# A change to a kernel

A Trainium2 kernel in raw Bass. Each change is traced through the code before it is run; then its result is given, and at the end why.

## The inputs

The reference program's inputs, by name, type and shape:

~~~text
x: float32 [1250, 768]
src: int32 [41250]
dst: int32 [41250]
L0_gnn_W_fc: float32 [64, 64]
L0_gnn_attn_l: float32 [12, 64]
L0_gnn_attn_r: float32 [12, 64]
L0_gnn_W_res: float32 [64, 64]
L0_mix_w_qkv: float32 [768, 2304]
L0_mix_w_proj: float32 [768, 768]
L0_mix_b_proj: float32 [768]
L0_ffn_Wg: float32 [3, 768]
L0_ffn_W1: float32 [3, 768, 384]
L0_ffn_b1: float32 [3, 384]
L0_ffn_W2: float32 [3, 384, 768]
L0_ffn_b2: float32 [3, 768]
L1_gnn_W: float32 [768, 768]
L1_gnn_b: float32 [768]
L1_mix_W_qkv: float32 [768, 2304]
L1_mix_b_qkv: float32 [2304]
L1_mix_W_proj: float32 [768, 768]
L1_mix_b_proj: float32 [768]
L1_ffn_ln1_g: float32 [768]
L1_ffn_ln1_b: float32 [768]
L1_ffn_qkv_w: float32 [768, 2304]
L1_ffn_qkv_b: float32 [2304]
L1_ffn_proj_w: float32 [768, 768]
L1_ffn_proj_b: float32 [768]
L1_ffn_ln2_g: float32 [768]
L1_ffn_ln2_b: float32 [768]
L1_ffn_gate_w: float32 [768, 8]
L1_ffn_w1: float32 [8, 768, 384]
L1_ffn_b1: float32 [8, 384]
L1_ffn_w2: float32 [8, 384, 768]
L1_ffn_b2: float32 [8, 768]
~~~

## The kernel

This version passes the check below. Parts that the changes do not touch are left out, as marked.

~~~python
from contextlib import ExitStack
import concourse.bass as bass
from concourse import mybir
F32 = mybir.dt.float32
F16 = mybir.dt.float16
F32R = mybir.dt.float32r
BF16 = mybir.dt.bfloat16
I32 = mybir.dt.int32
ALU = mybir.AluOpType
ACT = mybir.ActivationFunctionType
AX_X = mybir.AxisListType.X
P = 128
N = 1250
D = 768
KT = D // P
TT = 125
NT = N // TT
H = 12
E = 41250
# ... lines 20 to 23 left out
BIG = 3.0e38
# ... lines 25 to 48 left out
def stage_adjacency(nc, g, src, dst):
    g.new_stage()
    with ExitStack() as c:
# ... lines 52 to 64 left out
        before = g.sb(c, "before", [NT, NT], F32)
# ... lines 66 to 69 left out
        SLOTS = 2
# ... lines 71 to 82 left out
        used = g.sem("adj_onehots_used")
# ... lines 84 to 91 left out
        with nc.Block() as block:
# ... lines 93 to 99 left out
            def _(pool):
# ... lines 101 to 111 left out
                with pool.Fori(0, NT) as b:
                    pool.wait_ge(staged_s, b + 1)
                    pool.sem_inc(mask_turn, 1)
                    pool.tensor_scalar(no_edge_row, staged[:, :], 0.5, -BIG, ALU.is_lt, ALU.mult).then_inc(masked_s, 1)
                    pool.wait_ge(masked_s, b + 2)
                    pool.tensor_copy(g.no_edge[:, bass.ds(b, 1)].squeeze(1), no_edge_row).then_inc(mask_kept, 1)
                    pool.wait_ge(mask_kept, b + 1)
            @block.vector
            def _(dve):
# ... lines 121 to 138 left out
                dve.scalar_tensor_tensor(out=touches[:, :], in0=range_rows[:, 1], scalar=block_lo[:, 0:1],
                                         in1=touches[:, :], op0=ALU.is_ge, op1=ALU.mult).then_inc(vec, 1)
                dve.wait_ge(vec, 9)
                dve.tensor_tensor(range_rows[:, :, :], tile_idf[:, :, :], wide(touches[:, :], 2), ALU.mult).then_inc(vec, 1)
# ... lines 143 to 145 left out
                dve.tensor_scalar(first_last[:, 2:3], first_last[:, 1:2], -1.0, float(ES), ALU.mult, ALU.add).then_inc(cnt, 1)
# ... lines 147 to 160 left out
                dve.sem_inc(used, SLOTS)
                with dve.Fori(0, NT) as b:
# ... lines 163 to 165 left out
                    with dve.Fori(lo, hi) as i:
                        t = nc.s_assert_within(dve.snap(i + shift), 0, ES - 1)
                        slot = dve.snap(i % SLOTS)
                        dve.wait_ge(used, i + 1)
# ... lines 170 to 190 left out
            def _(pe):
# ... lines 192 to 205 left out
                with pe.Fori(0, NT) as b:
# ... lines 207 to 212 left out
                    with pe.Fori(lo, hi) as i:
# ... lines 214 to 220 left out
                        op.then_inc(used, 1)
# ... lines 222 to 262 left out
def stage_store(nc, g, out, add=None):
# ... lines 264 to 302 left out
def stage_norm(nc, g, name, src, dst, gamma=None, beta=None, acc=None):
    g.new_stage()
    with ExitStack() as c:
# ... lines 306 to 322 left out
        with nc.Block() as block:
            if gamma is not None:
# ... lines 325 to 329 left out
            def _(pe):
# ... lines 331 to 335 left out
                for n, (c0, w) in enumerate(CHUNKS):
                    total(n, lambda k: src[:, k, c0:c0 + w], n, summed)
# ... lines 338 to 341 left out
            def _(act):
                def to_mean(n):
# ... lines 344 to 347 left out
                    act.activation(mean[:, n % 2, 0:w], ps[n][:, 0:w], ACT.Copy, scale=1.0 / D).then_inc(meaned, 1)
                def to_square(n):
# ... lines 350 to 353 left out
                    act.activation(square[:, n % 2, :, 0:w], dst[:, :, c0:c0 + w], ACT.Square).then_inc(squared, 1)
                def to_std(n):
# ... lines 356 to 359 left out
                    act.activation(std[:, n % 2, 0:w], ps[3 + n][:, 0:w], ACT.Sqrt, bias=g.eps5[:, 0:1],
                                   scale=1.0 / D).then_inc(rooted, 1)
# ... lines 362 to 369 left out
                if gamma is not None:
                    act.wait_ge(gb_loaded, 32)
                    act.wait_ge(scaled, n_ch)
                    for k in range(KT):
                        act.activation(dst[:, k, :], dst[:, k, :], ACT.Identity, bias=gb[:, 1, k:k + 1], scale=gb[:, 0, k:k + 1])
            @block.vector
            def _(dve):
                if acc is not None:
                    dve.tensor_tensor(acc[:, :, :], acc[:, :, :], src[:, :, :], ALU.add).then_inc(acc_added, 1)
                    dve.wait_ge(acc_added, 1)
                for n, (c0, w) in enumerate(CHUNKS):
                    dve.wait_ge(meaned, n + 1)
                    dve.tensor_tensor(dst[:, :, c0:c0 + w], src[:, :, c0:c0 + w], wide(mean[:, n % 2, 0:w], KT),
                                      ALU.subtract).then_inc(centred, 1)
                for n, (c0, w) in enumerate(CHUNKS):
# ... lines 385 to 390 left out
                    dve.tensor_tensor(dst[:, :, c0:c0 + w], dst[:, :, c0:c0 + w], wide(rstd[:, n % 2, 0:w], KT),
                                      ALU.mult).then_inc(scaled, 1)
def stage_gat_project(nc, g, W):
    g.new_stage()
    with ExitStack() as c:
# ... lines 396 to 415 left out
        with nc.Block() as block:
# ... lines 417 to 421 left out
            def _(sp):
                sp.wait_ge(cleared, 2)
                for n, w in enumerate((W["L0_gnn_W_fc"], W["L0_gnn_W_res"])):
                    for h in range(2):
                        sp.dma_start(w_rows[64 * h:64 * h + 64, n, 64 * h:64 * h + 64], w).then_inc(loaded, 16)
                for n, a in enumerate((W["L0_gnn_attn_l"], W["L0_gnn_attn_r"])):
                    sp.dma_start(attn_rows[:, n], a.rearrange("(p h) e -> p (h e)", h=2)).then_inc(loaded, 16)
                sp.dma_start(g.counts_dram, g.counts_T[:, :, :]).then_inc(spilled, 16)
# ... lines 430 to 434 left out
            def _(pe):
# ... lines 436 to 445 left out
                for t in range(NT):
                    if t >= 3:
                        pe.wait_ge(ft_kept, t - 2)
                    for k in range(KT):
                        op = pe.matmul(ps[2 * (t % 3) + k // 3][0:TT, (k % 3) * (P + 4):(k % 3 + 1) * (P + 4)],
                                       g.y_T[:, k, t * TT:(t + 1) * TT], rhs[:, k], start=True, stop=True)
                    op.then_inc(projected, 1)
                for t in range(NT):
# ... lines 454 to 456 left out
                    pe.transpose(ps[6 + t % 2][0:H, 0:TT], g.a_cols[:, t, 0], g.ident[0:TT, 0:TT]).then_inc(a_turned, 1)
            @block.vector
            def _(dve):
# ... lines 460 to 470 left out
                for t in range(NT):
                    dve.wait_ge(projected, t + 1)
                    for h in range(2):
                        part = ps[2 * (t % 3) + h][0:TT, 0:3 * (P + 4)].rearrange("p (k j) -> p k j", k=3)
                        for n in range(2):
                            op = dve.tensor_copy(g.a_cols[:, t, n, 6 * h:6 * h + 6].rearrange("p (k j) -> p k j", k=3),
# ... lines 477 to 489 left out
def stage_gat_rows(nc, g):
    g.new_stage()
    with ExitStack() as c:
# ... lines 493 to 501 left out
        with nc.Block() as block:
# ... lines 503 to 508 left out
            def _(dve):
                a1, a2 = g.a_cols[:, :, 0], g.a_cols[:, :, 1]
                dve.tensor_tensor(e_sum[:, :, :], a2, g.a1_max[:, :, :], ALU.add).then_inc(chain, 1)
                dve.wait_ge(chain, 1)
                dve.scalar_tensor_tensor(out=e_max[:, :, :], in0=e_sum[:, :, :], scalar=0.2, in1=e_sum[:, :, :],
                                         op0=ALU.mult, op1=ALU.max).then_inc(chain, 1)
                dve.wait_ge(chain, 2)
                dve.tensor_tensor(uv[:, :, 0], a2, e_max[:, :, :], ALU.subtract).then_inc(chain, 1)
                dve.scalar_tensor_tensor(out=uv[:, :, 1], in0=a2, scalar=0.2, in1=e_max[:, :, :],
                                         op0=ALU.mult, op1=ALU.subtract).then_inc(chain, 1)
                dve.tensor_scalar(g.a1_fifth[:, :, :], a1, 0.2, None, ALU.mult).then_inc(chain, 1)
# ... lines 520 to 527 left out
                        pe.wait_ge(row_kept, t - 1)
                    pe.transpose(ps[t % 2][0:2 * H, 0:TT], uv[:, t].rearrange("p n h -> p (n h)"),
                                 g.ident[0:TT, 0:TT]).then_inc(turned, 1)
def stage_gat_attend(nc, g):
# ... lines 532 to 539 stand in the diff
        v_wide = g.sb(c, "v_wide", [TT, 2, N], F32)
        ft_one = g.sb(c, "ft_one", [TT, 2, NT, P], F32)
        ring = g.sb(c, "gat_ring", [TT, SLOTS, N], F32)
        den = g.sb(c, "gat_den", [P, N], F32)
        agg = g.sb(c, "gat_agg", [P, N], F32)
# ... lines 545 to 556 stand in the diff
        inv_s = g.sem("gata_inverted")
        mean_s = g.sem("gata_normed")
        res_s = g.sem("gata_residual")
        res_added = g.sem("gata_residual_added")
# ... lines 561 to 569 left out
        with nc.Block() as block:
            @block.sync
            def _(sp):
                for h in range(2):
                    for wide_t, o in ((u_wide, 0), (v_wide, H)):
                        sp.dma_start(wide_t[:, h], g.uv_dram[h + o:h + o + 1, :].partition_broadcast(TT)).then_inc(uv_loaded[h], 16)
                with sp.Fori(1, KT) as p:
                    for h in range(2):
                        sp.wait_ge(high_s, n2 * p - n2 + NT * (h + 1))
                        for wide_t, o in ((u_wide, 0), (v_wide, H)):
                            sp.dma_start(wide_t[:, h], g.uv_dram[bass.ds(p * 2 + h + o, 1), :].partition_broadcast(TT)).then_inc(uv_loaded[h], 16)
            @block.gpsimd
            def _(pool):
                def wait(sem, value):
                    pool.wait_ge(sem, value)
                    pool.sem_inc(pool_turn, 1)
                def load_ft(p, h):
                    ftp = g.ft[:, :, bass.ds(p, 1), :].squeeze(2)
                    pool.tensor_copy(ft_one[:, h, :, own[h]], ftp[:, :, own[h]]).then_inc(ft_s, 1)
                def body(p, q):
                    for i in range(n2):
                        if i == 0:
                            wait(used, n2 * p + SLOTS)
                            load_ft(p, 1)
# ... lines 594 to 602 stand in the diff
                load_ft(0, 0)
                pairs(pool, body)
            @block.scalar
            def _(act):
                act.sem_inc(taken, 2)
                def lower(p, i):
                    h, j = i // NT, i % NT
# ... lines 610 to 616 stand in the diff
                    for n, (c0, w) in enumerate(CHUNKS):
                        act.activation(den[own[h], c0:c0 + w], ps[3 * h + n][other[h], 0:w], ACT.Copy)
                        op = act.activation(agg[own[h], c0:c0 + w], ps[3 * h + n][own[h], 0:w], ACT.Copy)
                    op.then_inc(taken, 1)
# ... lines 621 to 631 stand in the diff
                    take(p, 0)
                pairs(act, body)
                take(KT - 1, 1)
            @block.vector
            def _(dve):
                dve.sem_inc(used, SLOTS)
# ... lines 638 to 645 left out
                def norm(q):
                    dve.wait_ge(inv_s, 3 * q + 3)
                    dve.tensor_tensor(agg[:, :], agg[:, :], den[:, :], ALU.mult).then_inc(mean_s, 1)
# ... lines 649 to 653 left out
                def add(q):
                    dve.wait_ge(res_added, 3 * q + 4)
                    xq = g.x_T[:, bass.ds(q, 1), :].squeeze(1)
                    dve.scalar_tensor_tensor(out=xq, in0=agg[:, :], scalar=0.0, in1=xq, op0=ALU.max, op1=ALU.add).then_inc(added, 1)
                def body(p, q):
# ... lines 659 to 678 stand in the diff
                            if i == 11:
                                norm(q)
                            if i in (12, 14, 17):
                                add_residual(q, {12: 0, 14: 1, 17: 2}[i])
# ... lines 683 to 692 left out
            def _(pe):
                def residual(q, n):
                    c0, w = CHUNKS[n]
                    pe.wait_ge(res_added, 3 * q + (2 if n == 2 else 1))
                    pe.matmul(ps[6 + n % 2][:, 0:w], g.w_res[:, :], g.y_T[:, bass.ds(q, 1), c0:c0 + w].squeeze(1),
                              start=True, stop=True).then_inc(res_s, 1)
                def body(p, q):
                    for i in range(n2):
                        h, j = i // NT, i % NT
# ... lines 702 to 711 stand in the diff
                        op.then_inc(used, 1)
                        if q is not None and i in (2, 12):
                            for n in ((0, 1) if i == 2 else (2,)):
# ... lines 715 to 719 left out
def project_T(pe, banks, w, src):
    for k in range(KT):
        for n, (c0, wd) in enumerate(CHUNKS):
            op = pe.matmul(banks[n][:, 0:wd], w[:, k], src[:, k, c0:c0 + wd], start=(k == 0), stop=(k == KT - 1))
    return op
def stage_mix0(nc, g, w_qkv, src, o_T, spare):
    g.new_stage()
    with ExitStack() as c:
# ... lines 728 to 768 left out
        n2 = 2 * NT
        with nc.Block() as block:
            @block.sync
            def _(sp):
                with sp.Fori(0, KT) as p:
                    sp.wait_ge(w_used, p + 1)
                    for n in range(3):
                        sp.dma_start(w[:, :, n], w_qkv.rearrange("(k f) (n m) -> f k n m", f=P, n=3)[:, :, n, bass.ds(p * P, P)]).then_inc(loaded, 16)
                    for h in range(2):
                        sp.wait_ge(maxed, n2 * p + 1)
                        sp.dma_start(a1_wide[:, h], g.a1_dram[bass.ds(2 * p + h, 1), :].partition_broadcast(TT)).then_inc(wide_s[h], 16)
# ... lines 780 to 786 left out
            def _(pe):
                pe.wait_ge(ones_s, 1)
                with pe.Fori(0, KT) as p:
                    pe.wait_ge(loaded, 48 * p + 48)
                    pe.wait_ge(taken, 3 * p + 1)
                    project_T(pe, ps[0:3], w[:, :, 0], src).then_inc(projected, 1)
                    for t in range(NT):
                        for kk in range(KT):
                            op = pe.matmul(ps[3 + t // 2][0:TT, (t % 2) * 256:(t % 2) * 256 + 256],
                                           src[:, kk, t * TT:(t + 1) * TT], w[:, kk, 1:3, :],
# ... lines 797 to 823 left out
            def _(dve):
                with dve.Fori(0, KT) as p:
                    def most(k0, k1):
                        for i in range(k0, k1):
# ... lines 828 to 830 left out
                            dve.wait_ge(maxed, n2 * p + i + 1)
                            dve.sem_inc(max_turn, 1)
                            dve.tensor_tensor_reduce(masked[:, :], a1_wide[:, h], g.no_edge[:, b], 1.0, -BIG,
# ... lines 834 to 854 left out
                    for n in range(2):
                        dve.tensor_tensor(kv[:, n], ps[3][:, n * P:(n + 1) * P], g.pair_mask[:, :], ALU.mult).then_inc(kv_s, 1)
                    most(17, n2)
                    dve.wait_ge(maxed, n2 * p + n2 + 1)
                    dve.tensor_copy(g.a1_max[:, :, bass.ds(2 * p, 2)], pair_max[:, :, :]).then_inc(max_kept, 1)
# ... lines 860 to 862 left out
                    for n, (c0, wd) in enumerate(CHUNKS):
                        dve.wait_ge(inv_s, 3 * p + n + 1)
                        op = dve.tensor_tensor(o_T[:, bass.ds(p, 1), c0:c0 + wd].squeeze(1), q_low[:, c0:c0 + wd], inv[:, c0:c0 + wd], ALU.mult)
                    op.then_inc(done, 1)
# ... lines 867 to 873 stand in the diff
        bias_sb = g.sb(c, f"{name}_bias", [P, mt], F32)
        bias_x = g.sb(c, f"{name}_bias_x", [P, mt], F32)
        t_sb = g.sb(c, f"{name}_t", [P, N], F32) if add_to is not None else None
        loaded = [g.sem(f"{name}_w_loaded{i}") for i in range(2)]
        bias_loaded = g.sem(f"{name}_bias_loaded")
        bias_s = g.sem(f"{name}_bias_scaled")
        summed = g.sem(f"{name}_summed")
# ... lines 881 to 886 stand in the diff
            def _(sp):
                if expert is None:
                    w_of, b_of = w, bias
                else:
                    e = sp.value_load(expert, min_val=0, max_val=w.shape[0] - 1)
                    w_of = w[bass.ds(e, 1)].squeeze(0)
                    b_of = bias[bass.ds(e, 1)].squeeze(0)
# ... lines 894 to 896 left out
                for m in range(1, mt):
# ... lines 898 to 900 left out
                if refill is not None:
                    sp.dma_start(*refill).then_inc(refilled, 16)
                    sp.wait_ge(refilled, 16)
            @block.tensor
            def _(pe):
                for m in range(mt):
# ... lines 907 to 909 left out
                    for k in range(kt):
                        for n, (c0, wd) in enumerate(CHUNKS):
                            op = pe.matmul(ps[3 * (m % 2) + n][:, 0:wd], w_sb[:, m % 2, k], src[:, k, c0:c0 + wd],
                                           start=(k == 0), stop=(k == kt - 1))
                    op.then_inc(summed, 1)
            @block.scalar
            def _(act):
                act.wait_ge(bias_loaded, 16)
                act.activation(bias_x[:, :], bias_sb[:, :], ACT.Copy, scale=scale).then_inc(bias_s, 1)
                act.wait_ge(bias_s, 1)
                for m in range(mt):
                    act.wait_ge(summed, m + 1)
                    if add_to is not None and m >= 1:
                        act.wait_ge(added, m)
                    for n, (c0, wd) in enumerate(CHUNKS):
# ... lines 925 to 930 stand in the diff
                    for m in range(mt):
                        dve.wait_ge(taken, m + 1)
                        if times is None:
                            op = dve.tensor_tensor(add_to[:, m], add_to[:, m], t_sb[:, :], ALU.add)
                        else:
# ... lines 936 to 941 stand in the diff
    with ExitStack() as c:
        wg = g.sb(c, "choose_wg", [P, KT, NE], F32)
        mean = g.sb(c, "choose_mean", [P, KT], F32)
        mean_wide = g.sb(c, "choose_mean_wide", [P, KT, P], F32)
# ... lines 946 to 950 left out
        exp_s = g.sem("choose_exp")
# ... lines 952 to 955 left out
        with nc.Block() as block:
# ... lines 957 to 961 left out
            def _(dve):
# ... lines 963 to 967 left out
                step(dve.tensor_reduce(mean[:, :], src[:, :, :], AX_X, ALU.add))
                dve.tensor_scalar(mean_wide[:, :, :], mean[:, :].unsqueeze(2).broadcast_to([P, KT, P]), 1.0 / N, None,
                                  ALU.mult).then_inc(mean_s, 1)
                dve.wait_ge(logits, 1)
                dve.tensor_reduce(s[:, top], ps[0][:, 0:NE], AX_X, ALU.max, negate=True).then_inc(top_s, 1)
                dve.wait_ge(exp_s, 1)
                step(dve.reciprocal(s[:, inv], s[:, total]))
                step(dve.tensor_scalar(s[:, prob], s[:, exps], s[:, inv], None, ALU.mult))
# ... lines 976 to 979 left out
                step(dve.scalar_tensor_tensor(out=s[:, nof], in0=s[:, is2], scalar=2.0, in1=s[:, is1], op0=ALU.mult, op1=ALU.max))
                dve.tensor_copy(expert, s[:, nof])
            @block.scalar
            def _(act):
                act.wait_ge(top_s, 1)
                act.activation(s[:, exps], ps[0][:, 0:NE], ACT.Exp, bias=s[:, top], accum_out=s[:, total]).then_inc(exp_s, 1)
# ... lines 986 to 992 left out
def stage_gcn(nc, g, w_gcn, bias, src, x_T):
    g.new_stage()
    HALF = D // 2
    with ExitStack() as c:
# ... lines 997 to 1016 left out
        with nc.Block() as block:
            @block.sync
            def _(sp):
                for i in range(2):
                    sp.dma_start(w[:, i], w_gcn.rearrange("(k f) m -> f k m", f=P)[:, :, i * HALF:(i + 1) * HALF]).then_inc(loaded, 16)
                sp.dma_start(bias_sb[:, :], bias.rearrange("(m f) -> f m", f=P), allow_slow_non_contiguous=True).then_inc(loaded, 16)
            @block.tensor
            def _(pe):
                pe.wait_ge(looped, NT)
                for n, (c0, wd) in enumerate(CHUNKS):
                    for j in range(NT):
                        op = pe.matmul(ps[n][:, 0:wd], g.ones[0:TT, :], g.counts_T[:, j, c0:c0 + wd], start=(j == 0), stop=(j == NT - 1))
# ... lines 1029 to 1034 left out
                for i in range(2 * NT):
# ... lines 1036 to 1038 left out
                    for k in range(KT):
                        op = pe.matmul(ps[4 + i % 4][0:TT, 0:HALF], src[:, k, t * TT:(t + 1) * TT], w[:, i // NT, k],
# ... lines 1041 to 1043 left out
                for m in range(KT):
                    if m >= 2:
                        pe.wait_ge(scaled, m - 1)
                    for j in range(NT):
                        for n, (c0, wd) in enumerate(CHUNKS):
                            op = pe.matmul(ps[3 * (m % 2) + n][:, 0:wd], h[:, j, m * P:(m + 1) * P], g.counts_T[:, j, c0:c0 + wd],
# ... lines 1050 to 1052 left out
            def _(act):
# ... lines 1054 to 1057 left out
                for i in range(2 * NT):
                    t, half = i % NT, i // NT
                    act.wait_ge(projected, i + 1)
                    act.activation(h[:, t, half * HALF:(half + 1) * HALF], ps[4 + i % 4][0:TT, 0:HALF], ACT.Copy,
                                   scale=norm_cols[:, t:t + 1]).then_inc(h_s, 1)
            @block.vector
            def _(dve):
                for j in range(NT):
                    own = g.counts_T[:, j, j * TT:(j + 1) * TT]
# ... lines 1067 to 1074 left out
                for m in range(KT):
# ... lines 1076 to 1078 left out
                    for n, (c0, wd) in enumerate(CHUNKS):
                        op = dve.tensor_tensor(t_sb[:, m % 2, c0:c0 + wd], ps[3 * (m % 2) + n][:, 0:wd], norm[:, c0:c0 + wd], ALU.mult)
# ... lines 1081 to 1084 left out
def stage_mix1(nc, g, w_qkv, b_qkv, src, o_T):
    g.new_stage()
    EPS = 1e-6
    with ExitStack() as c:
# ... lines 1089 to 1137 left out
        with nc.Block() as block:
            @block.vector
            def _(dve):
                def keep_kv(p, b):
# ... lines 1142 to 1147 left out
                    dve.tensor_tensor(v_two[:, bass.ds(slot, 1), 2 * b:2 * b + 2].squeeze(1), kvb[:, :, 1], wide(bias_kv[:, 1], 2),
# ... lines 1149 to 1241 left out
            def _(sp):
                def load(sem, p, parts):
                    for n in parts:
                        sp.dma_start(w[:, :, n], w_qkv.rearrange("(k f) (n m) -> f k n m", f=P, n=3)[:, :, n, bass.ds(p * P, P)]).then_inc(sem, 16)
                def load_bias(p):
                    for n in range(2):
                        sp.dma_start(bias_kv[:, n], b_qkv.rearrange("(n m) -> n m", n=3)[n + 1:n + 2, bass.ds(p * P, P)].partition_broadcast(TT)).then_inc(kv_bias_loaded, 16)
# ... lines 1249 to 1264 left out
            def _(pe):
                def project_q(p):
                    pe.wait_ge(wq_loaded, 16 * p + 16)
                    project_T(pe, ps[0:3], w[:, :, 0], src).then_inc(q_projected, 1)
# ... lines 1269 to 1335 left out
            def _(act):
# ... lines 1337 to 1341 left out
                def body(p, more):
# ... lines 1343 to 1350 left out
                    for i, (c0, wd) in enumerate(CHUNKS):
                        act.wait_ge(pe_s, 15 * p + PE_OF[f"cons{i}"])
                        act.activation(alloc[:, c0:c0 + wd], ps[RING[i]][:, 0:wd], ACT.Sigmoid, bias=eps[:, 0:1]).then_inc(act_s, 1)
# ... lines 1354 to 1359 left out
def stage_attention(nc, g, w_qkv, b_qkv, src, o_T):
# ... lines 1361 to 1365 left out
    with ExitStack() as c:
# ... lines 1367 to 1407 left out
        with nc.Block() as block:
            @block.sync
            def _(sp):
                sp.dma_start(bias_qk[:, :, :], b_qkv[0:2 * D].rearrange("(n m f) -> f n m", f=P, n=2), allow_slow_non_contiguous=True).then_inc(bias_loaded, 16)
                with sp.Fori(0, KT) as p:
                    sp.wait_ge(w_used, p + 1)
                    for n in range(3):
                        sp.dma_start(w[:, :, n], w_qkv.rearrange("(k f) (n m) -> f k n m", f=P, n=3)[:, :, n, bass.ds(p * P, P)]).then_inc(loaded, 16)
                    sp.wait_ge(v_s, 3 * p + 1)
                    sp.dma_start(bias_v[:, :, :].rearrange("p h e -> p (h e)"),
                                 b_qkv.rearrange("(n m) -> n m", n=3)[2:3, bass.ds(p * P, P)].partition_broadcast(TT)).then_inc(v_bias_loaded, 16)
# ... lines 1419 to 1438 left out
            def _(pe):
                pe.wait_ge(filled, 9)
                with pe.Fori(0, KT) as p:
                    pe.wait_ge(loaded, 48 * p + 48)
                    pe.wait_ge(exped, CH * p + NC)
                    project_T(pe, ps[3:6], w[:, :, 0], src).then_inc(projected, 1)
                    pe.wait_ge(taken, 2 * p + 1)
                    project_T(pe, ps[0:3], w[:, :, 1], src).then_inc(projected, 1)
# ... lines 1447 to 1490 left out
                    AHEAD = 4
# ... lines 1492 to 1516 left out
            def _(act):
# ... lines 1518 to 1520 left out
                with act.Fori(0, KT) as p:
                    for i, (to, b0) in enumerate(((q_a, 3), (k_a, 0))):
                        act.wait_ge(projected, 5 * p + i + 1)
                        for n, (c0, wd) in enumerate(CHUNKS):
                            for h in range(2):
                                op = act.activation(to[own[h], h, c0:c0 + wd], ps[b0 + n][own[h], 0:wd], ACT.Identity,
                                                    bias=bias_qk[own[h], i, bass.ds(p, 1)])
# ... lines 1528 to 1534 left out
                    for i in range(STEPS):
                        act.wait_ge(summed, STEPS * p + i + 1)
                        for n, (c0, wd) in enumerate(CHUNKS):
                            act.wait_ge(scored, CH * p + NC * i + n + 1)
                            act.activation(prob[:, i % 2, c0:c0 + wd], ps[3 + n][0:TT, 0:wd], ACT.Exp, scale=0.125).then_inc(exped, 1)
# ... lines 1540 to 1543 left out
            def _(dve):
# ... lines 1545 to 1550 left out
                with dve.Fori(0, KT) as p:
# ... lines 1552 to 1576 left out
                    def shift(h):
# ... lines 1578 to 1580 left out
                        dve.tensor_tensor(q_b[shift_rows[h], h].rearrange("p (t n) -> p t n", n=TT), wide(ps[6][0:NT, 0:TT], NT),
                                          block_mask[:, :, :], ALU.mult).then_inc(shifts, 1)
                    def finish(h):
# ... lines 1584 to 1586 left out
                        dve.tensor_tensor(o_T[own[h], bass.ds(p, 1), :].squeeze(1), raw[own[h], h], inv[own[h], :], ALU.mult).then_inc(done, 1)
# ... lines 1588 to 1600 left out
def stage_gates(nc, g, gate_w, b2, src, z_T, y_high, y_low):
    g.new_stage()
    NE = 8
    with ExitStack() as c:
# ... lines 1605 to 1609 left out
        lower = g.sb(c, "gates_lower", [TT, NE, NE], F32)
# ... lines 1611 to 1627 left out
        high_s = g.sem("gates_y_high")
        ps = g.psum
        with nc.Block() as block:
# ... lines 1631 to 1638 left out
            def _(pool):
                pool.memset(lower[:, :, :], 1.0).then_inc(lower_s, 1)
# ... lines 1641 to 1664 left out
            def _(act):
                for k in range(KT):
                    act.activation(y_high[:, k], src[:, k], ACT.Copy).then_inc(high_s, 1)
# ... lines 1668 to 1670 left out
            def _(dve):
# ... lines 1672 to 1676 left out
                for k in range(KT):
                    dve.wait_ge(high_s, k + 1)
# ... lines 1679 to 1688 left out
                step(dve.tensor_tensor(equal[:, :, :, :], equal[:, :, :, :], lower[:, :, :].unsqueeze(1).broadcast_to([TT, NT, NE, NE]), ALU.mult))
# ... lines 1690 to 1692 left out
                step(dve.scalar_tensor_tensor(out=diff[:, :, :], in0=rank[:, :, :], scalar=2.0, in1=diff[:, :, :], op0=ALU.is_lt, op1=ALU.mult))
                step(dve.tensor_reduce(top[:, :, 1:2], diff[:, :, :], AX_X, ALU.add))
                step(dve.reciprocal(top[:, :, 2:3], top[:, :, 1:2]))
                dve.tensor_tensor(gate[:, :, :], diff[:, :, :], top[:, :, 2:3].broadcast_to([TT, NT, NE]), ALU.mult).then_inc(gated, 1)
# ... lines 1697 to 1704 left out
def stage_experts(nc, g, w1, b1, w2, y_high, y_low, spare, acc):
    g.new_stage()
    NE, HT = 8, 3
    with ExitStack() as c:
# ... lines 1709 to 1738 left out
        with nc.Block() as block:
            @block.sync
            def _(sp):
# ... lines 1742 to 1745 left out
                with sp.Fori(1, NE) as e:
                    sp.wait_ge(w1_low, e)
                    sp.dma_start(w1_raw, w1_v[:, bass.ds(e, 1)].squeeze(1)).then_inc(w1_loaded, 16)
                    sp.wait_ge(w2_low, e)
                    sp.dma_start(w2_raw, w2_v[:, bass.ds(e, 1)].squeeze(1)).then_inc(w2_loaded, 16)
                    sp.wait_ge(gated, HT * e)
                    sp.dma_start(gate, g.gates_dram[bass.ds(e, 1), :].partition_broadcast(P)).then_inc(gate_loaded, 16)
# ... lines 1753 to 1766 left out
            def _(pe):
                def products(banks, hl, k_tiles, cols, right, chunks, sem):
# ... lines 1769 to 1775 left out
                    if sem is not None:
# ... lines 1777 to 1779 left out
                def second(e):
# ... lines 1781 to 1783 left out
                    for m in range(KT):
# ... lines 1785 to 1787 left out
                        if DOWN_BANKS[m] is not Z:
# ... lines 1789 to 1814 left out
            def _(act):
                def high_of(hl, raw, loaded, e, last_used, sem):
                    act.wait_ge(loaded, 16 * e + 16)
                    if last_used is not None:
                        act.wait_ge(*last_used)
                    act.activation(hl[:, 0], raw, ACT.Copy).then_inc(sem, 1)
                def gelu(e, m):
                    act.wait_ge(up, HT * e + m + 1)
                    act.wait_ge(hid_low, HT * e + m + 1)
                    for n, (c0, wd) in enumerate(CHUNKS):
                        op = act.activation(hid[:, m, c0:c0 + wd], ps[UP_BANKS[m][n]][:, 0:wd], ACT.Gelu,
                                            bias=b1_sb[:, bass.ds(e, 1), m:m + 1].squeeze(1))
# ... lines 1827 to 1848 left out
            def _(dve):
# ... lines 1850 to 1852 left out
                def body(e):
                    dve.wait_ge(gate_loaded, 16 * e + 16)
                    for m in range(HT):
                        dve.wait_ge(made, HT * e + m + 1)
                        dve.tensor_tensor(hid[:, m], hid[:, m], gate, ALU.mult).then_inc(gated, 1)
# ... lines 1858 to 1869 left out
class Ground:
    def __init__(self, nc, ctx):
# ... lines 1872 to 1878 left out
        self.no_edge = None
    def sb(self, ctx, name, shape, dt):
        return ctx.enter_context(self.nc.sbuf_tensor(name, shape, dt))
    def sem(self, name):
        s = self.nc.alloc_semaphore(name)
        self.stage_sems.append(s)
        return s
# ... lines 1886 to 1892 left out
def program(nc, x, src, dst, W, out, until=None):
    with ExitStack() as ctx:
# ... lines 1895 to 1897 left out
        g.y_T = g.sb(ctx, "y_T", [P, KT, N], F32)
        counts_memory, gat_memory, no_edge_memory = (ctx.enter_context(ExitStack()) for _ in range(3))
        counts = g.sb(counts_memory, "counts_T", [P, NT, N], F32)
        g.counts_T = counts[0:TT]
        g.ft = g.sb(gat_memory, "ft", [TT, NT, KT, P], F32)
        g.a_cols = g.sb(gat_memory, "a_cols", [TT, NT, 2, H], F32)
        g.a1_fifth = g.sb(gat_memory, "a1_fifth", [TT, NT, H], F32)
# ... lines 1905 to 1910 stand in the diff
        stage_norm(nc, g, "ln0", g.x_T, g.y_T)
        if until == "ln0":
            g.x_T = g.y_T
            return stage_store(nc, g, out)
        g.a1_dram = nc.dram_tensor("a1_rows_dram", (H, N), F32).ap()
        g.uv_dram = nc.dram_tensor("uv_rows_dram", (2 * H, N), F32).ap()
        stage_gat_project(nc, g, W)
        with ExitStack() as c:
# ... lines 1919 to 1925 stand in the diff
        gat_memory.close()
        if until in ('gat', 'mix0'):
            return stage_store(nc, g, out)
        stage_norm(nc, g, "ln1", g.x_T, g.y_T)
        with ExitStack() as c:
            weight = g.sb(c, "ffn0_weight", [P, 1], F32)
# ... lines 1932 to 1938 stand in the diff
            return stage_store(nc, g, out)
        stage_norm(nc, g, "ln2", g.x_T, g.y_T)
        stage_gcn(nc, g, W["L1_gnn_W"], W["L1_gnn_b"], g.y_T, g.x_T)
        if until == "gcn":
            return stage_store(nc, g, out)
        counts_memory.close()
        with ExitStack() as c:
            o_T = g.sb(c, "o_T1", [P, KT, N], F32)
            stage_mix1(nc, g, W["L1_mix_W_qkv"], W["L1_mix_b_qkv"], g.y_T, o_T)
            stage_linear(nc, g, "mix1_proj", W["L1_mix_W_proj"], W["L1_mix_b_proj"], o_T, KT, KT, ACT.Sigmoid, add_to=g.x_T, scale=2.0)
        if until == "mix1":
            return stage_store(nc, g, out)
        z_T = g.y_T
        stage_norm(nc, g, "ln3", g.x_T, z_T)
        with ExitStack() as c:
            o_T = g.sb(c, "o_T2", [P, KT, N], F32)
            with ExitStack() as c2:
                zn_T = g.sb(c2, "zn_T", [P, KT, N], F32)
                stage_norm(nc, g, "ln4", z_T, zn_T, W["L1_ffn_ln1_g"], W["L1_ffn_ln1_b"])
                stage_attention(nc, g, W["L1_ffn_qkv_w"], W["L1_ffn_qkv_b"], zn_T, o_T)
            stage_linear(nc, g, "att_proj", W["L1_ffn_proj_w"], W["L1_ffn_proj_b"], o_T, KT, KT, ACT.Identity, add_to=z_T)
        stage_norm(nc, g, "ln5", z_T, z_T, W["L1_ffn_ln2_g"], W["L1_ffn_ln2_b"], acc=g.x_T)
# ... lines 1961 to 1963 left out
        stage_gates(nc, g, W["L1_ffn_gate_w"], W["L1_ffn_b2"], g.y_T, g.x_T, y_high, y_low)
        stage_experts(nc, g, W["L1_ffn_w1"], W["L1_ffn_b1"], W["L1_ffn_w2"], y_high, y_low,
                      g.y_T[:, :, :].rearrange("p k n -> p (k n)"), g.x_T)
        stage_store(nc, g, out)
_INS = ['x', 'src', 'dst', 'L0_gnn_W_fc', 'L0_gnn_attn_l', 'L0_gnn_attn_r', 'L0_gnn_W_res', 'L0_mix_w_qkv', 'L0_mix_w_proj', 'L0_mix_b_proj', 'L0_ffn_Wg', 'L0_ffn_W1', 'L0_ffn_b1', 'L0_ffn_W2', 'L0_ffn_b2', 'L1_gnn_W', 'L1_gnn_b', 'L1_mix_W_qkv', 'L1_mix_b_qkv', 'L1_mix_W_proj', 'L1_mix_b_proj', 'L1_ffn_ln1_g', 'L1_ffn_ln1_b', 'L1_ffn_qkv_w', 'L1_ffn_qkv_b', 'L1_ffn_proj_w', 'L1_ffn_proj_b', 'L1_ffn_ln2_g', 'L1_ffn_ln2_b', 'L1_ffn_gate_w', 'L1_ffn_w1', 'L1_ffn_b1', 'L1_ffn_w2', 'L1_ffn_b2']
def kernel(**inputs):
# ... lines 1970 to 1974 left out
    arrays, W = {}, {}
    for name in _INS:
        a = _np.ascontiguousarray(inputs[name])
        arrays[f"in_{name}_dram"] = a
        W[name] = nc.dram_tensor(f"in_{name}_dram", a.shape, _mybir.dt.from_np(a.dtype), kind="ExternalInput").ap()
    out = nc.dram_tensor("out_0_dram", (N, D), F32, kind="ExternalOutput").ap()
    program(nc, W["x"], W["src"], W["dst"], W, out)
    r = _run(nc, [arrays], core_ids=[0])
    return r.results[0]["out_0_dram"]
~~~

## The check

Each version is built for the chip and then run in the instruction-level simulator with its race detector on. The run must end, and the outputs must be finite and agree with the reference within bounds. A version can fail by a data race, a semaphore race, a deadlock, NaN or inf, wrong values, a read of memory that it has not written, or a refusal by the build. The simulator fills memory that was never written with NaN and refuses most reads of bytes that still belong to an earlier tile.

## Change 1, to the kernel above

~~~diff
--- before.py
+++ after.py
@@ -532,8 +532,10 @@
     g.new_stage()
     SLOTS = 5
     n2 = 2 * NT
-    WEIGHED_BY_DVE = [i for i in range(n2) if i % 5 in (0, 2)]
-    WEIGHED_BY_POOL = [i for i in range(n2) if i not in WEIGHED_BY_DVE]
+    BY_DVE = [i for i in range(n2) if i % 10 in (0, 3, 6)]
+    BY_POOL = [i for i in range(n2) if i not in BY_DVE]
+    LOW_BY_DVE = [i for i in range(n2) if i % 10 in ()]
+    LOW_BY_ACT = [i for i in range(n2) if i not in LOW_BY_DVE]
     assert n2 % SLOTS == 0
     with ExitStack() as c:
         u_wide = g.sb(c, "u_wide", [TT, 2, N], F32)
@@ -545,12 +547,11 @@
         ones_s = g.sem("gata_ones")
         uv_loaded = [g.sem(f"gata_uv{i}") for i in range(2)]
         ft_s = g.sem("gata_ft")
-        low_s = g.sem("gata_low")
-        raised = g.sem("gata_raised")
+        low_act, low_dve = g.sem("gata_low_by_act"), g.sem("gata_low_by_dve")
         high_s = g.sem("gata_high")
         exp_s = g.sem("gata_exp")
-        prob_pool = g.sem("gata_prob_by_pool")
-        prob_dve = g.sem("gata_prob_by_dve")
+        log_pool = g.sem("gata_log_by_pool")
+        log_dve = g.sem("gata_log_by_dve")
         used = g.sem("gata_used")
         taken = g.sem("gata_taken")
         clamped = g.sem("gata_clamped")
@@ -594,9 +595,9 @@
                         if i == NT + 5:
                             wait(used, n2 * p + NT + SLOTS)
                             load_ft(nc.gpsimd.snap((p + 1) % KT) if q is not None else 1, 0)
-                        if i in WEIGHED_BY_POOL:
-                            wait(exp_s, n2 * p + i + 1)
-                            pool.tensor_tensor(ring[:, i % SLOTS], ring[:, i % SLOTS], g.counts_T[:, i % NT], ALU.mult).then_inc(prob_pool, 1)
+                        if i in BY_POOL:
+                            wait(high_s, n2 * p + i + 1)
+                            pool.tensor_tensor(ring[:, i % SLOTS], ring[:, i % SLOTS], g.counts_T[:, i % NT], ALU.add).then_inc(log_pool, 1)
                 pool.memset(ft_one[:, 0, :, other[0]], 1.0).then_inc(ones_s, 1)
                 pool.wait_ge(ones_s, 1)
                 pool.memset(ft_one[:, 1, :, other[1]], 1.0).then_inc(ones_s, 1)
@@ -610,7 +611,7 @@
                     act.wait_ge(uv_loaded[h], 32 * p + 32)
                     act.wait_ge(used, n2 * p + i + 1)
                     act.activation(ring[:, i % SLOTS], v_wide[:, h], ACT.Identity,
-                                   bias=g.a1_fifth[:, j, bass.ds(2 * p + h, 1)]).then_inc(low_s, 1)
+                                   bias=g.a1_fifth[:, j, bass.ds(2 * p + h, 1)]).then_inc(low_act, 1)
                 def take(p, h):
                     act.wait_ge(used, n2 * p + NT * (h + 1) + SLOTS)
                     act.wait_ge(added, p + 1)
@@ -621,11 +622,15 @@
                 def body(p, q):
                     AHEAD = 2
                     for i in range(AHEAD):
-                        lower(p, i)
+                        if i in LOW_BY_ACT:
+                            lower(p, i)
                     for i in range(n2):
-                        act.wait_ge(high_s, n2 * p + i + 1)
+                        if i in BY_DVE:
+                            act.wait_ge(log_dve, len(BY_DVE) * p + BY_DVE.index(i) + 1)
+                        else:
+                            act.wait_ge(log_pool, len(BY_POOL) * p + BY_POOL.index(i) + 1)
                         act.activation(ring[:, i % SLOTS], ring[:, i % SLOTS], ACT.Exp).then_inc(exp_s, 1)
-                        if i + AHEAD < n2:
+                        if i + AHEAD in LOW_BY_ACT:
                             lower(p, i + AHEAD)
                         if i == 3 and q is not None:
                             take(q, 1)
@@ -659,20 +664,19 @@
                     for i in range(n2):
                         h, j = i // NT, i % NT
                         dve.wait_ge(uv_loaded[h], 32 * p + 32)
-                        dve.wait_ge(low_s, n2 * p + i + 1)
-                        op = dve.scalar_tensor_tensor(out=ring[:, i % SLOTS], in0=u_wide[:, h],
-                                                      scalar=g.a_cols[:, j, 0, bass.ds(2 * p + h, 1)],
-                                                      in1=ring[:, i % SLOTS], op0=ALU.add, op1=ALU.max)
-                        if i in WEIGHED_BY_DVE:
-                            op.then_inc(high_s, 1)
+                        if i in LOW_BY_DVE:
+                            dve.wait_ge(used, n2 * p + i + 1)
+                            dve.tensor_scalar(ring[:, i % SLOTS], v_wide[:, h], g.a1_fifth[:, j, bass.ds(2 * p + h, 1)], None,
+                                              ALU.add).then_inc(low_dve, 1)
+                            dve.wait_ge(low_dve, len(LOW_BY_DVE) * p + LOW_BY_DVE.index(i) + 1)
                         else:
-                            op.then_inc(raised, 1)
-                            dve.wait_ge(raised, len(WEIGHED_BY_POOL) * p + WEIGHED_BY_POOL.index(i) + 1)
-                            dve.tensor_scalar(ring[:, i % SLOTS], ring[:, i % SLOTS], 0.0, None, ALU.min).then_inc(high_s, 1)
-                        if i - 2 in WEIGHED_BY_DVE:
-                            dve.wait_ge(exp_s, n2 * p + i - 1)
-                            dve.scalar_tensor_tensor(out=ring[:, (i - 2) % SLOTS], in0=ring[:, (i - 2) % SLOTS], scalar=1.0,
-                                                     in1=g.counts_T[:, (i - 2) % NT], op0=ALU.min, op1=ALU.mult).then_inc(prob_dve, 1)
+                            dve.wait_ge(low_act, len(LOW_BY_ACT) * p + LOW_BY_ACT.index(i) + 1)
+                        dve.scalar_tensor_tensor(out=ring[:, i % SLOTS], in0=u_wide[:, h],
+                                                 scalar=g.a_cols[:, j, 0, bass.ds(2 * p + h, 1)],
+                                                 in1=ring[:, i % SLOTS], op0=ALU.add, op1=ALU.max).then_inc(high_s, 1)
+                        if i in BY_DVE:
+                            dve.wait_ge(high_s, n2 * p + i + 1)
+                            dve.tensor_tensor(ring[:, i % SLOTS], ring[:, i % SLOTS], g.counts_T[:, j], ALU.add).then_inc(log_dve, 1)
                         if q is not None:
                             if i in (5, 7, 9):
                                 invert(q, (i - 5) // 2)
@@ -702,10 +706,7 @@
                         if j == 0:
                             pe.wait_ge(taken, 2 * p + h + 1)
                             pe.wait_ge(ft_s, 2 * p + h + 1)
-                        if i in WEIGHED_BY_DVE:
-                            pe.wait_ge(prob_dve, len(WEIGHED_BY_DVE) * p + WEIGHED_BY_DVE.index(i) + 1)
-                        else:
-                            pe.wait_ge(prob_pool, len(WEIGHED_BY_POOL) * p + WEIGHED_BY_POOL.index(i) + 1)
+                        pe.wait_ge(exp_s, n2 * p + i + 1)
                         for n, (c0, w) in enumerate(CHUNKS):
                             op = pe.matmul(ps[3 * h + n][:, 0:w], ft_one[:, h, j], ring[:, i % SLOTS, c0:c0 + w],
                                            start=(j == 0), stop=(j == NT - 1))
@@ -867,7 +868,8 @@
                     dve.wait_ge(max_kept, p + 1)
                     dve.wait_ge(done, p + 1)
                     dve.sem_inc(max_turn, 1)
-def stage_linear(nc, g, name, w, bias, src, kt, mt, func, dst=None, add_to=None, scale=1.0, times=None, expert=None, refill=None):
+def stage_linear(nc, g, name, w, bias, src, kt, mt, func, dst=None, add_to=None, scale=1.0, times=None, expert=None, refill=None,
+                 logs=None):
     g.new_stage()
     with ExitStack() as c:
         w_sb = g.sb(c, f"{name}_w", [P, 2, kt, P], F32)
@@ -881,6 +883,7 @@
         taken = g.sem(f"{name}_taken")
         added = g.sem(f"{name}_added")
         refilled = g.sem(f"{name}_refilled")
+        raised, logged, signed, joined = (g.sem(f"{name}_{x}") for x in ("raised", "logged", "signed", "joined"))
         ps = g.psum
         with nc.Block() as block:
             @block.sync
@@ -925,6 +928,10 @@
                         out = dst[:, m, c0:c0 + wd] if add_to is None else t_sb[:, c0:c0 + wd]
                         op = act.activation(out, ps[3 * (m % 2) + n][:, 0:wd], func, bias=bias_x[:, m:m + 1], scale=scale)
                     op.then_inc(taken, 1)
+                    if logs is not None and m >= 1:
+                        for j in (2 * m - 2, 2 * m - 1):
+                            act.wait_ge(raised, j + 1)
+                            act.activation(logs[:, j % 5], logs[:, j % 5], ACT.Ln).then_inc(logged, 1)
             if add_to is not None:
                 @block.vector
                 def _(dve):
@@ -936,6 +943,21 @@
                             op = dve.scalar_tensor_tensor(out=add_to[:, m], in0=t_sb[:, :], scalar=times,
                                                           in1=add_to[:, m], op0=ALU.mult, op1=ALU.add)
                         op.then_inc(added, 1)
+                        if logs is None or m == 0:
+                            continue
+                        counts = refill[0]
+                        for j in (2 * m - 2, 2 * m - 1):
+                            dve.wait_ge(refilled, 16)
+                            if j >= 5:
+                                dve.wait_ge(joined, j - 4)
+                            dve.tensor_scalar(logs[:, j % 5], counts[:, j], 0.5, None, ALU.max).then_inc(raised, 1)
+                        for j in (2 * m - 2, 2 * m - 1):
+                            dve.wait_ge(raised, j + 1)
+                            dve.tensor_scalar(counts[:, j], counts[:, j], -0.5, BIG, ALU.add, ALU.mult).then_inc(signed, 1)
+                        for j in (2 * m - 2, 2 * m - 1):
+                            dve.wait_ge(logged, j + 1)
+                            dve.wait_ge(signed, j + 1)
+                            dve.tensor_tensor(counts[:, j], counts[:, j], logs[:, j % 5], ALU.min).then_inc(joined, 1)
 def stage_choose(nc, g, w_gate, src, weight, expert):
     g.new_stage()
     NE = 3
@@ -1905,6 +1927,7 @@
         g.w_res = g.sb(gat_memory, "w_res", [P, P], F32)
         g.a1_max = g.sb(gat_memory, "a1_max", [TT, NT, H], F32)
         g.no_edge = g.sb(no_edge_memory, "no_edge", [TT, NT, N], BF16)
+        no_edge_flat = g.no_edge[:, :, :].rearrange("p j n -> p (j n)")
         g.counts_dram = nc.dram_tensor("counts_dram", (TT, NT * N), F32).ap().rearrange("p (j n) -> p j n", j=NT)
         stage_adjacency(nc, g, src, dst)
         stage_load(nc, g, x)
@@ -1919,7 +1942,7 @@
             o_T = g.sb(c, "o_T", [P, KT, N], F32)
             stage_mix0(nc, g, W["L0_mix_w_qkv"], g.y_T, o_T, counts[:, :, :].rearrange("p j n -> p (j n)"))
             stage_linear(nc, g, "mix0_proj", W["L0_mix_w_proj"], W["L0_mix_b_proj"], o_T, KT, KT, ACT.Identity, add_to=g.x_T,
-                         refill=(g.counts_T[:, :, :], g.counts_dram))
+                         refill=(g.counts_T, g.counts_dram), logs=no_edge_flat[:, 0:5 * 2 * N].bitcast(F32).rearrange("p (j n) -> p j n", j=5))
         no_edge_memory.close()
         stage_gat_rows(nc, g)
         stage_gat_attend(nc, g)
@@ -1932,7 +1955,8 @@
             expert = g.sb(c, "ffn0_expert", [P, 1], I32)
             hid_T = g.sb(c, "ffn0_hid_T", [P, 3, N], F32)
             stage_choose(nc, g, W["L0_ffn_Wg"], g.y_T, weight[:, :], expert[:, :])
-            stage_linear(nc, g, "ffn0_up", W["L0_ffn_W1"], W["L0_ffn_b1"], g.y_T, KT, 3, ACT.Gelu, dst=hid_T, expert=expert[0:1, 0:1])
+            stage_linear(nc, g, "ffn0_up", W["L0_ffn_W1"], W["L0_ffn_b1"], g.y_T, KT, 3, ACT.Gelu, dst=hid_T, expert=expert[0:1, 0:1],
+                         refill=(g.counts_T, g.counts_dram))
             stage_linear(nc, g, "ffn0_down", W["L0_ffn_W2"], W["L0_ffn_b2"], hid_T, 3, KT, ACT.Identity, add_to=g.x_T,
                          times=weight[:, 0:1], expert=expert[0:1, 0:1])
         if until == "ffn0":
~~~

### Trace

Step 1. Hunks in order.
- attend lists: BY_DVE = i%10 in (0,3,6), BY_POOL the rest, LOW_BY_DVE empty, LOW_BY_ACT all 20.
- attend sems: low_act, low_dve, log_pool, log_dve replace low_s, raised, prob_pool, prob_dve.
- Pool: waits high_s, adds counts_T to a ring slot, increments log_pool.
- Scalar `lower`: increments low_act. Scalar body: Exp waits log_dve or log_pool.
- DVE: scalar_tensor_tensor increments high_s; for BY_DVE it adds counts_T and increments log_dve; both min clamps go.
- PE: waits exp_s.
- stage_linear: `logs`, four sems, Ln on Scalar, three groups of DVE ops on counts.
- program: no_edge viewed as fp32 [TT,5,N]; ffn0_up gains a refill of counts_T.

Step 2. Index lists. BY_DVE = 0,3,6,10,13,16 (6); BY_POOL has 14. `i % 10 in ()` is always false, so LOW_BY_ACT is 0..19. Per pass: low_act 20, high_s 20, log_dve 6, log_pool 14, exp_s 20. The waits at p=1 are log_dve 6+1 for i=0, and log_pool 14+1 for i=1. At i=19, BY_POOL.index is 13, giving 14p+14. These equal the producers' counts.

Step 3. Does the ring keep its order? For i=5, slot 0: `act.wait_ge(used, n2 * p + i + 1)` is 6 at p=0, which is the initial 5 plus one matmul group, i=0. Identity writes the slot, low_act=6, DVE raises it, high_s=6. Pool waits high_s 6, adds, and Scalar waits its log_pool count. Exp gives exp_s=6 and PE waits for that. For i=6, `dve.wait_ge(high_s, n2 * p + i + 1)` separates the two same-engine DVE instructions. This wait matters, because the Trainium skill's Vector engine page says a same-engine read-after-write is not made safe by the DRAIN. Each handoff has its wait.

Step 4. Among the removed waits: Pool on exp_s, Scalar on high_s, DVE on exp_s, DVE on raised, PE on prob_*. PE on exp_s now covers its read, since Exp is the last writer. SP still waits `high_s, n2 * p - n2 + NT * (h + 1)`. At p=1,h=0 that is 10, by which point stt 0..9 have read u_wide and lower 0..9 have read v_wide. The refill of u_wide/v_wide is ordered.

Step 5. Can attend stall? Scalar issues lower 0 and 1 first, then Exp(i), then lower(i+2). DVE i=1 needs low_act 2, already issued before Exp(0). Scalar at i=3 does take(q,1), needing the previous pass's matmuls, whose Exps are issued. take(p,0) stands after the loop, when all 20 lowers exist. Pool at i=15 waits used 20p+15, i.e. matmul group 9 finished; that needs Exp 9, independent of Pool 15. PE's residual(q,2) at i=12 depends on DVE's add_residual(q,0) at i=12, whose low needs only matmul group 7. No cycle appears. pool_turn's receivers, if any, are left out.

Step 6. The logs view: no_edge is 10*1250 bf16 = 25000 B per partition; 5*1250 fp32 = 25000 B. It fits exactly, and `no_edge_memory.close()` follows the linear stage. mix0, the last reader of the mask, has ended its Block. DVE writes every slot before Ln reads it: `act.wait_ge(raised, j + 1)`.

Step 7. Slots and order in stage_linear, mt=6: m=1 handles j=0,1; m=3 j=4,5; m=5 j=8,9. j=5 reuses slot 0 and waits joined 1, done at m=1. j=9 waits joined 5, while 8 are done. The rewrite of counts[:, j] waits raised j+1, so the earlier read is complete. The min waits logged and signed. All ten blocks are converted.

Step 8. Does waiting for the refill at m=1 lock the pipeline? The refill DMA is issued after SP's loop to m=5. DVE stops at refilled; Scalar has given taken=2 before waiting raised 1. Two banks sets and two weight slots need summed 4 for weight 5, hence PE m=3, hence taken 2, which exists. The exact waits (898 to 900, 907 to 909) are left out; with two-deep buffers this just clears.

Step 9. Who restores plain counts? GCN reads g.counts_T as counts. ffn0_up's refill loads counts_dram, written from the plain counts in gat_project, and SP waits refilled 16. attend has ended by then. Closed.

Step 10. Operand values: BIG=3.0e38. `dve.tensor_scalar(counts[:, j], counts[:, j], -0.5, BIG, ALU.add, ALU.mult)`:
- count 0: -0.5*3e38 = -1.5e38.
- count 1: +1.5e38.
- count 2: 1.5*3e38 = 4.5e38, above the fp32 maximum of about 3.4e38, so +inf.
Do counts of 2 occur? E=41250 edges fall on 1250*1250=1562500 cells. If drawn freely, E²/(2*1562500) is about 544 repeated pairs. The tensor is one of counts, and the new Ln would serve nothing if all were 0 or 1. Repeats are expected, though the input data are not shown.

Step 11. Does the inf spread? min(+inf, ln 2)=0.693, so the joined value is finite and arithmetically right. The inf lives in counts_T between `signed` and `joined`, and is both produced by one instruction and read by the next. The final output would not carry it, but an inf on the way is a stated failure form.

Step 12. Remaining values. For count 0, ln 0.5=-0.693 against -1.5e38 gives -1.5e38. Adding an exponent of tens leaves that, and Exp gives 0. A column with no edge has e_max about -6e37, u about +6e37, sum -9e37, Exp 0. So the dropped clamps at 0 and 1 are not missed: positive exponents belonged only to non-edges. For count c, exp(x+ln c)=c·exp(x), within table accuracy.

Step 13. Legality. Pool's tensor_tensor add is SBUF only; Ln reads and writes fp32 SBUF; no PSUM operand is added. Neighbouring slots and sems are separate.

Step 14. Weighing. Ordering, slots, deadlock and final arithmetic hold on the printed lines. The one definite defect is the overflow of (count-0.5)*3e38 for count 2 or more, in mix0_proj, before attend runs. It depends on data, not schedule, and on whether intermediate infinities are rejected. The forecast is that an inf on the way stops this version, with a substantial chance that the min hides it and the kernel passes.

Verdict before the run: it produces NaN or inf (chance of passing: 45 in 100).

### Result

The version produced NaN or inf.

~~~text
NonfiniteError: counts_T has 53 nonfinite elements, 0.03392%
~~~

## Trying a fix

Step 10 found this fault. `counts_T` is the tensor that its `BIG` product overwrites, and 53 elements at 0.03392% are a share of 156250, exactly one `[TT, N]` block; 53 also agrees with a tenth of its 544 repeated pairs. The repair needs a finite marker for every count.

~~~diff
--- before.py
+++ after.py
@@ -954,9 +954,9 @@
                         for j in (2 * m - 2, 2 * m - 1):
                             dve.wait_ge(raised, j + 1)
-                            dve.tensor_scalar(counts[:, j], counts[:, j], -0.5, BIG, ALU.add, ALU.mult).then_inc(signed, 1)
+                            dve.tensor_scalar(counts[:, j], counts[:, j], 0.5, -BIG, ALU.is_lt, ALU.mult).then_inc(signed, 1)
                         for j in (2 * m - 2, 2 * m - 1):
                             dve.wait_ge(logged, j + 1)
                             dve.wait_ge(signed, j + 1)
-                            dve.tensor_tensor(counts[:, j], counts[:, j], logs[:, j % 5], ALU.min).then_inc(joined, 1)
+                            dve.tensor_tensor(counts[:, j], counts[:, j], logs[:, j % 5], ALU.add).then_inc(joined, 1)
 def stage_choose(nc, g, w_gate, src, weight, expert):
     g.new_stage()
~~~

The marker is now -3e38 for count 0 and zero for any other, so no count can overflow. Adding the logarithm gives ln c on edges and about -3e38 elsewhere. A column without edges adds about 6e37 and stays finite and negative, so Exp gives 0. Waits are unchanged. The remaining risk lies in the attend stage, which the failed run had not reached: an ordering that rests on left-out lines, such as the users of `pool_turn`, or a second wrong value. Chance of passing: 77 in 100.

The patched version passed the check.

The run confirms that the overflow is gone and that the attend stage, with the new sums, also passes; the patched version was not run on a chip. The patch cures the fault at its source: the marker is a comparison times `-BIG`, at most 3.0e38 in size whatever the count. It gives up nothing of the change and leaves every wait in place. Replacing `ALU.min` by `ALU.add` is required with it, since min(0, ln 2) would be 0.

## Why change 1 failed

The rule is fp32 range, from the code's arithmetic: a factor near the maximum may multiply only values known not to exceed about 1. That a stored inf fails the version is shown by the run: its message names `counts_T`, an intermediate tensor.

Before the change no printed line scaled a count by `BIG`. The printed mask line, `pool.tensor_scalar(no_edge_row, staged[:, :], 0.5, -BIG, ALU.is_lt, ALU.mult)`, multiplies a comparison, which is 0 or 1, and the attend stage multiplied by the plain counts.

By the code's arithmetic a chip would not be harmed: the next instruction takes `ALU.min` with ln(count), which replaces +inf by a finite log. The checker objects to the intermediate value. No chip was run.

The trace in hindsight. Step 10 decided it. The result settles its doubt whether counts of 2 occur, and step 14's doubt whether an inf that `min` later removes counts as a failure.

Step 8 rested on left-out weight-load and bank waits; the patched version keeps that structure and ended, which supports no deadlock there. Step 5 leaned on partly hidden residual waits, and the run ended there too.

Step 12's -9e37 for an edge-free column holds with a marker of -1.5e38. With the patched marker of -3e38 the same sum is about -2.4e38, so Exp still gives 0. A repair that merely shrank the factor would have to keep the marker beyond -6e37 for this column to stay negative.

To carry over. When a mask is built by scaling a count by a near-maximum fp32 constant, evaluate the product at the largest count, not only at 0 and 1; a later `min` that hides the inf does not stop a check of intermediate values.
